# A change to a kernel

A Trainium2 kernel in Tile. Each change is traced through the code before it is run; then its result is given, and at the end why.

## The inputs

From the reference program:

~~~python
kernel_name = 'mk_adj_seq_d2_adj_512_4fa527'
~~~

The reference program's inputs, by name, type and shape:

~~~text
x: float32 [2708, 512]
adj: int32 [2708, 2708]
L0_gnn_Wq: float32 [512, 512]
L0_gnn_bq: float32 [512]
L0_gnn_Wk: float32 [512, 512]
L0_gnn_bk: float32 [512]
L0_gnn_Wv: float32 [512, 512]
L0_gnn_bv: float32 [512]
L0_gnn_Wo: float32 [512, 512]
L0_gnn_bo: float32 [512]
L0_gnn_W1: float32 [2048, 512]
L0_gnn_b1: float32 [2048]
L0_gnn_W2: float32 [512, 2048]
L0_gnn_b2: float32 [512]
L0_gnn_ln1_g: float32 [512]
L0_gnn_ln1_b: float32 [512]
L0_gnn_ln2_g: float32 [512]
L0_gnn_ln2_b: float32 [512]
L1_gnn_Wq: float32 [512, 512]
L1_gnn_bq: float32 [512]
L1_gnn_Wk: float32 [512, 512]
L1_gnn_bk: float32 [512]
L1_gnn_Wv: float32 [512, 512]
L1_gnn_bv: float32 [512]
L1_gnn_Wo: float32 [512, 512]
L1_gnn_bo: float32 [512]
L1_gnn_W1: float32 [2048, 512]
L1_gnn_b1: float32 [2048]
L1_gnn_W2: float32 [512, 2048]
L1_gnn_b2: float32 [512]
L1_gnn_ln1_g: float32 [512]
L1_gnn_ln1_b: float32 [512]
L1_gnn_ln2_g: float32 [512]
L1_gnn_ln2_b: float32 [512]
~~~

## The kernel

This version passes the check below. Parts that the changes do not touch are left out, as marked.

~~~python
from contextlib import ExitStack
import concourse.bass as bass
import concourse.tile as tile
from concourse import mybir
from concourse.masks import make_identity
from concourse._compat import with_exitstack
F32 = mybir.dt.float32
I32 = mybir.dt.int32
U16 = mybir.dt.uint16
BF16 = mybir.dt.bfloat16
AF = mybir.ActivationFunctionType
ALU = mybir.AluOpType
AX = mybir.AxisListType
PSUM = bass.MemoryType.PSUM
DRAM = bass.MemoryType.DRAM
P = 128
DM = 512
NH = 8
DK = DM // NH
FF = 2048
NC = DM // P
NP = NH // 2
NFC = FF // P
TB = 512
KB = 512
EPS = 1e-5
NEG = -1.0e9
LOWEST = -3.0e38
SAFE = 60.0
LIST = 24
SEG = 247
CAPS = (22, 14, 13, 12, 12, 11, 11, 10, 10, 9, 9, 9, 9, 8, 8, 8, 7, 7, 7, 6, 5, 3)
SLOTS = 2
# ... lines 34 to 40 stand in the diff
OWN = 11
EARLY = 3
PACE = (0.62, 0.72)
@with_exitstack
def by_rows(ctx: ExitStack, tc: tile.TileContext, x, xT, adj, layers, out):
    nc = tc.nc
    N = x.shape[0]
    NT = (N + P - 1) // P
    NKB = (N + KB - 1) // KB
    blocks = [(b, min(TB, N - b)) for b in range(0, N, TB)]
    const = ctx.enter_context(tc.tile_pool(name="const", bufs=1))
    big = ctx.enter_context(tc.tile_pool(name="big", bufs=1))
    dram = ctx.enter_context(tc.tile_pool(name="dram", bufs=1, space=DRAM))
    ident = const.tile([P, P], F32, name="ident")
    make_identity(nc, ident)
    mhalf = const.tile([P, 1], F32, name="mhalf")
    nc.gpsimd.memset(mhalf, -0.5)
    qT_d = dram.tile([DM, N], F32, name="qT_d")
    cT_d = dram.tile([DM, N], F32, name="cT_d")
    x1_d = dram.tile([N, DM], F32, name="x1_d")
    x1T_d = dram.tile([DM, N], F32, name="x1T_d")
    def chunked(ap):
        return ap.rearrange("(c p) n -> p c n", p=P)
# ... lines 64 to 67 left out
    def project(w, srcT):
        kT = big.tile([P, NP, N], F32, tag="kT", name="kT")
        v = big.tile([P, NT, DM], F32, tag="v", name="v")
        with tc.tile_pool(name="pw", bufs=1) as pw, tc.tile_pool(
            name="px", bufs=3
        ) as px, tc.tile_pool(name="pp", bufs=4, space=PSUM) as pp:
            xs = {}
            def load(i):
                b, bw = blocks[i]
# ... lines 77 to 80 left out
            for n in ("Wk", "Wq", "Wv"):
                wt[n] = pw.tile([P, NC, DM], F32, tag=n, name=n)
                nc.sync.dma_start(out=wt[n], in_=chunked(w[n]))
            bk = pw.tile([P, NC], F32, name="bk")
            nc.sync.dma_start(out=bk, in_=w["bk"])
            bq = pw.tile([P, NC], F32, name="bq")
            nc.sync.dma_start(out=bq, in_=w["bq"])
            bv = spread(pw, w["bv"], "bv")
            for i, (b, bw) in enumerate(blocks):
                if i + 1 < len(blocks):
                    load(i + 1)
                xg = xs.pop(i)
                for m in range(NC):
                    ps = pp.tile([P, TB], F32, tag="ps", name="ps")
                    for c in range(NC):
                        nc.tensor.matmul(
                            ps[:, :bw],
                            wt["Wk"][:, c, m * P : (m + 1) * P],
# ... lines 99 to 102 left out
                    nc.scalar.activation(
                        kT[:, m, b : b + bw], ps[:, :bw], AF.Identity, bias=bk[:, m : m + 1]
                    )
                qs = px.tile([P, NC, TB], F32, tag="qs", name="qs", bufs=2)
                for m in range(NC):
                    ps = pp.tile([P, TB], F32, tag="ps", name="ps")
                    for c in range(NC):
                        nc.tensor.matmul(
                            ps[:, :bw],
                            wt["Wq"][:, c, m * P : (m + 1) * P],
# ... lines 113 to 116 left out
                    nc.vector.tensor_scalar(
                        qs[:, m, :bw], ps[:, :bw], bq[:, m : m + 1], DK**-0.5, ALU.add, ALU.mult
                    )
                nc.gpsimd.dma_start(out=chunked(qT_d)[:, :, b : b + bw], in_=qs[:, :, :bw])
                for t0 in range(0, bw, P):
                    r = min(P, bw - t0)
                    ps = pp.tile([P, TB], F32, tag="ps", name="ps")
                    for c in range(NC):
                        nc.tensor.matmul(
                            ps[:r, :DM],
                            xg[:, c, t0 : t0 + r],
                            wt["Wv"][:, c, :],
# ... lines 129 to 133 left out
    def attend(kT, v):
        with tc.tile_pool(name="aq", bufs=2) as aq, tc.tile_pool(
            name="am", bufs=2
        ) as am, tc.tile_pool(name="asc", bufs=4) as asc, tc.tile_pool(
            name="apt", bufs=6
        ) as apt, tc.tile_pool(name="asm", bufs=4) as asm, tc.tile_pool(
            name="ps_s", bufs=2, space=PSUM
        ) as ps_s, tc.tile_pool(name="ps_t", bufs=2, space=PSUM) as ps_t, tc.tile_pool(
            name="ps_c", bufs=2, space=PSUM
        ) as ps_c:
# ... lines 144 to 158 left out
            def scores(t, j):
                r = min(P, N - t * P)
                qt, mk = ready[t]
                s = [asc.tile([P, NT * P], F32, tag="s", name="s") for _ in range(2)]
# ... lines 163 to 165 left out
                for c in range(NKB):
                    k0, kw = c * KB, min(KB, N - c * KB)
                    ps = ps_s.tile([P, 2, KB], F32, tag="ps", name="ps")
                    for a in range(2):
                        hd = slice(a * DK, (a + 1) * DK)
# ... lines 171 to 177 left out
                    for a in range(2):
                        nc.vector.tensor_tensor_reduce(
# ... lines 180 to 182 left out
                            scale=1.0,
# ... lines 184 to 201 left out
                rb = asm.tile([P, 2, DK], F32, tag="rb", name="rb")
                nc.vector.tensor_copy(rb[:r], ri[:r].unsqueeze(2).to_broadcast([r, 2, DK]))
                return s, rb
            def weigh(t, j, s, rb, ct):
# ... lines 206 to 208 left out
                def flip(g):
                    pts = []
                    n = min(4, NT - g)
                    for a in range(2):
# ... lines 213 to 224 left out
                        pts.append(pt)
                    return g, n, pts
                def add(g, n, pts):
                    for i in range(n):
                        kt = g + i
                        kw = min(P, N - kt * P)
                        for a in range(2):
                            h = 2 * j + a
                            nc.tensor.matmul(
                                cp[a * DK : (a + 1) * DK, :r],
                                v[:kw, kt, h * DK : (h + 1) * DK],
# ... lines 236 to 247 left out
                for g in range(0, NT, 4):
                    now = flip(g)
                    if before is not None:
                        add(*before)
                    before = now
# ... lines 253 to 256 left out
            def finish(t, j, s, rb, ct):
                weigh(t, j, s, rb, ct)
                if j == NP - 1:
                    q0, r = t * P, min(P, N - t * P)
                    nc.gpsimd.dma_start(out=chunked(cT_d)[:, :, q0 : q0 + r], in_=ct[:, :, :r])
            prepare(0)
            pending = None
            for t in range(NT):
                ct = aq.tile([P, NP, P], F32, tag="ct", name="ct")
                for j in range(NP):
                    sr = scores(t, j)
                    if pending is not None:
                        finish(*pending)
# ... lines 270 to 272 left out
            finish(*pending)
    def feed_forward(w, src, dst, dstT):
        w1 = big.tile([P, NC, FF], F32, tag="kT", name="w1")
        w2 = big.tile([P, NFC, DM], F32, tag="v", name="w2")
        with tc.tile_pool(name="fw", bufs=1) as fw, tc.tile_pool(
            name="fx", bufs=2
        ) as fx, tc.tile_pool(name="fh", bufs=NFC) as fh, tc.tile_pool(
            name="fs", bufs=4
        ) as fs, tc.tile_pool(name="ps_o", bufs=2, space=PSUM) as ps_o, tc.tile_pool(
            name="ps_t", bufs=2, space=PSUM
        ) as ps_t, tc.tile_pool(name="ps_f", bufs=3, space=PSUM) as ps_f:
# ... lines 284 to 288 left out
            b1 = fw.tile([P, NFC], F32, name="b1")
            nc.sync.dma_start(out=b1, in_=w["b1"])
            inputs = {}
            def load(i):
                b, bw = blocks[i]
# ... lines 294 to 296 left out
                for t0 in range(0, bw, P):
# ... lines 298 to 301 left out
                    xs.append(xt)
                inputs[i] = (cg, xs)
            load(0)
            for f in range(0, FF, DM):
                nc.sync.dma_start(out=w1[:, :, f : f + DM], in_=chunked(w["W1"])[:, :, f : f + DM])
            for f in range(0, NFC, 4):
                nc.sync.dma_start(
                    out=w2[:, f : f + 4, :], in_=chunked(w["W2"])[:, f : f + 4, :]
# ... lines 310 to 327 left out
            def flip(z, r, to, t0):
# ... lines 329 to 331 left out
                nc.scalar.copy(to[:, :, t0 : t0 + r], tp[:, :, :r])
            def after_attention(i):
                b, bw = blocks[i]
                cg, xs = inputs.pop(i)
                hs = []
                for n, t0 in enumerate(range(0, bw, P)):
# ... lines 338 to 350 left out
                    hs.append(h)
                return hs
            def turn(i, hs):
                b, bw = blocks[i]
                hT = fx.tile([P, NC, TB], F32, tag="hT", name="hT")
                for n, t0 in enumerate(range(0, bw, P)):
# ... lines 357 to 360 left out
            def hidden(i, hT):
                b, bw = blocks[i]
                fts = []
                for f in range(NFC):
                    ps = ps_f.tile([P, TB], F32, tag="pf", name="pf")
                    for c in range(NC):
                        nc.tensor.matmul(
                            ps[:, :bw],
                            w1[:, c, f * P : (f + 1) * P],
# ... lines 370 to 374 left out
                    nc.scalar.activation(ft[:, :bw], ps[:, :bw], AF.Relu, bias=b1[:, f : f + 1])
                    fts.append(ft)
                return fts
            def finish(i, hs, fts):
                b, bw = blocks[i]
                oT = None
                if dstT is not None:
                    oT = fx.tile([P, NC, TB], F32, tag="cg", name="oT")
                for n, t0 in enumerate(range(0, bw, P)):
                    r = min(P, bw - t0)
                    ps = ps_o.tile([P, DM], F32, tag="po", name="po")
                    for f in range(NFC):
                        nc.tensor.matmul(
                            ps[:r],
                            fts[f][:, t0 : t0 + r],
                            w2[:, f, :],
                            start=(f == 0),
                            stop=(f == NFC - 1),
                        )
                    z = fs.tile([P, DM], F32, tag="z", name="z", bufs=3)
                    nc.vector.tensor_tensor(z[:r], ps[:r], hs[n][:r], ALU.add)
                    norm(z, r, g2, e2)
                    nc.gpsimd.dma_start(out=dst[b + t0 : b + t0 + r, :], in_=z[:r])
                    if oT is not None:
                        flip(z, r, oT, t0)
                if oT is not None:
                    nc.gpsimd.dma_start(out=chunked(dstT)[:, :, b : b + bw], in_=oT[:, :, :bw])
            hs = after_attention(0)
            hT = turn(0, hs)
            for i in range(len(blocks)):
                more = i + 1 < len(blocks)
# ... lines 406 to 409 left out
                if more:
                    hT = turn(i + 1, hs_next)
                finish(i, hs, fts)
                if more:
                    hs = hs_next
    for n, w in enumerate(layers):
        last = n == len(layers) - 1
        kT, v = project(w, xT if n == 0 else x1T_d)
        attend(kT, v)
        feed_forward(w, x if n == 0 else x1_d, out if last else x1_d, None if last else x1T_d)
@with_exitstack
def by_edges(ctx: ExitStack, tc: tile.TileContext, x, xT, adj, layers, out, good):
    nc = tc.nc
    N = x.shape[0]
    NT = (N + P - 1) // P
    LW = N - (NT - 1) * P
    NL = len(layers)
# ... lines 427 to 434 left out
    dram = ctx.enter_context(tc.tile_pool(name="dram", bufs=1, space=DRAM))
    wts = ctx.enter_context(tc.tile_pool(name="wts", bufs=1))
    rows = ctx.enter_context(tc.tile_pool(name="rows", bufs=1))
    small = ctx.enter_context(tc.tile_pool(name="small", bufs=4))
    dn = ctx.enter_context(tc.tile_pool(name="dn", bufs=2))
# ... lines 440 to 442 left out
    own = {}
    at = None
# ... lines 445 to 458 left out
    zT_d = [None] + [dram.tile([NT, P, NC, P], F32, name=f"zT_d{n}") for n in range(1, NL)]
# ... lines 460 to 463 left out
    def matrix(w, name, tag):
        src = chunked(w[name])
        t = wts.tile([P, src.shape[1], src.shape[2]], F32, tag=tag, name=tag)
        k = max(1, src.shape[1] // 4)
        for c in range(0, src.shape[1], k):
            nc.sync.dma_start(out=t[:, c : c + k, :], in_=src[:, c : c + k, :])
        return t
# ... lines 471 to 474 left out
    def given_column(w, name):
        t = small.tile([P, NC], F32, tag=name, name=name, bufs=1)
        nc.sync.dma_start(out=t, in_=w[name])
        return t
    def turned_row(col, name, scale):
        t = rows.tile([P, DM], F32, tag=name, name=name)
        dg = dn.tile([P, NC, P], F32, tag="row", name="dg", bufs=3)
        for c in range(NC):
            nc.vector.tensor_scalar(
                dg[:, c, :], ident, col[:, c : c + 1], scale, ALU.mult, ALU.mult
            )
        yield t
        pr = ps.tile([P, DM], F32, tag="g", name="pr")
        for c in range(NC):
            nc.tensor.matmul(pr[:, c * P : (c + 1) * P], ones, dg[:, c, :], start=True, stop=True)
        nc.vector.tensor_copy(t, pr)
# ... lines 491 to 495 left out
    def finish(steps):
        for _ in steps:
            pass
    def column(w, name):
        t = small.tile([P, NC], F32, tag=name, name=name, bufs=1)
# ... lines 501 to 504 left out
    def lists_of(pa):
# ... lines 506 to 558 left out
        def kept():
            t, tops = full.pop(0)
            nc.gpsimd.tensor_copy(eighth[: size(t), t, :], tops[: size(t), :, 7])
        def lists(t):
            q0, r = t * P, size(t)
            aj = pa.tile([P, N], I32, tag="aj", name="aj")
            if len(full) > 1:
                kept()
# ... lines 567 to 573 left out
            for k, (m, mw) in enumerate(parts):
                nc.vector.max(out=tops[:r, k, :], in_=code[:r, m : m + mw])
            full.append((t, tops))
# ... lines 577 to 588 left out
        def counted():
            while full:
                kept()
# ... lines 592 to 627 left out
            while step < LIST:
                nxt = pa.tile([P, LIST], F32, tag=f"run{k}", name=f"run{k}", bufs=1)
                nc.vector.tensor_copy(nxt[:, :step], run[:, :step])
                nc.vector.tensor_tensor(
                    nxt[:, step:], run[:, step:], run[:, : LIST - step], ALU.add
                )
                run, step, k = nxt, 2 * step, k + 1
# ... lines 635 to 642 left out
        def ranked(hot, before, half):
            at = pa.tile([P, NT], F32, tag="at", name="at", bufs=1)
            for h in range(2):
# ... lines 646 to 668 left out
                nc.vector.tensor_reduce(at[:, ts], hot[:, ts, :], AX.X, ALU.add)
            ranks = pa.tile([P, NT], I32, tag="ranks", name="ranks", bufs=1)
            nc.vector.tensor_copy(ranks, at)
            moved = []
            for t in range(NT):
# ... lines 674 to 680 left out
                    oob_is_err=False,
                )
                tc.declare_no_dep(move.ins, group="moved", reason="no two tokens have one rank")
                tc.add_to_no_dep_group("moved", move.ins)
                moved.append(move)
            back = nc.gpsimd.dma_start(
                out=new[:, : NT - 1, :],
                in_=rec_d[: (NT - 1) * P, :].rearrange("(g p) c -> p g c", p=P),
            )
            rest = nc.gpsimd.dma_start(out=new[:LW, NT - 1, :], in_=rec_d[(NT - 1) * P :, :])
            for load in (back, rest):
                for move in moved:
                    tc.add_manual_dep(
                        load.ins,
                        move.ins.name,
                        mybir.DependencyInfo(
                            mybir.DependencyClass.Sync, mybir.DependencyReason.DATA
                        ),
                        reason="every list is in its place",
                    )
            nc.gpsimd.tensor_copy(ident_i, new[:, :, LIST])
        def listed():
# ... lines 703 to 709 stand in the diff
            b = i % XBS * XB
            bw = min(XB, N - b)
            t = wts.tile([P, NC, XB], F32, tag=f"w1_{5 + i % 3}", name="xg")
            nc.sync.dma_start(out=t[:, :, :bw], in_=chunked(xT)[:, :, b : b + bw])
            xg.append(t)
        def tokens(t, again):
            i, c0 = t * P // XB, t * P % XB
            if c0 == 0 and len(xg) < 2 * XBS:
                load()
            xs = xg[i + again * XBS]
            return lambda c: xs[:, c, c0 : c0 + size(t)]
        cols = given_column(w, "bq"), given_column(w, "bk")
        load()
        wk = matrix(w, "Wk", "wk")
        turning = turned_row(cols[1], "bk", 1.0)
        bk = next(turning)
        finish(turning)
        wv = matrix(w, "Wv", "wv")
        pa = tc.tile_pool(name="pa", bufs=2)
        lists, counted, ranked, listed = lists_of(pa.__enter__())
        done, before = 0, None
        for t in range(NT):
            r = size(t)
            xs = tokens(t, 0)
            kv = wts.tile([P, 2 * DM], F32, tag=f"w2_{5 + t % 3}", name="kvs")
            k = project(xs, r, wk, "k")
            nc.vector.tensor_tensor(kv[:r, :DM], k[:r], bk[:r], ALU.add)
            v = project(xs, r, wv, "v")
            nc.scalar.copy(kv[:r, DM:], v[:r])
            if before:
                nc.scalar.dma_start(**before)
            before = dict(out=kv_d[0][t * P : t * P + r, :], in_=kv[:r])
            if t == 0:
                load()
            while done < min(NT, 1 + LEAD * t):
                lists(done)
# ... lines 746 to 751 stand in the diff
                wq = matrix(w, "Wq", "wq")
                turning = turned_row(cols[0], "bq", DK**-0.5)
                bq = next(turning)
                finish(turning)
        nc.scalar.dma_start(**before)
        return bq, wq, listed, pa, tokens
    def first_queries(bq, wq, listed, pa, tokens, meanwhile):
        nonlocal at
        xrs = [own_rows(g) for g in blocks[0]]
        made = []
        def written():
            t, qs = made.pop(0)
            if t + 2 < NT:
                out = q_d[0][t * P : (t + 2) * P, :].rearrange("(two p) c -> p two c", p=P)
                nc.sync.dma_start(out=out, in_=qs)
                return
            for i in range(2):
                r = size(t + i)
                nc.sync.dma_start(out=q_d[0][(t + i) * P : (t + i) * P + r, :], in_=qs[:r, i])
        for t in range(NT):
            r = size(t)
            q = project(tokens(t, 1), r, wq, "q")
            if t % 2 == 0:
                qs = wts.tile([P, 2, DM], F32, tag=f"w2_{5 + t // 2 % 3}", name="qs")
                made.append((t, qs))
            nc.vector.scalar_tensor_tensor(
                qs[:r, t % 2], q[:r], DK**-0.5, bq[:r], ALU.mult, ALU.add
            )
            if len(made) > 2:
                written()
            if t == OWN - 1:
# ... lines 783 to 794 stand in the diff
            written()
    def own_rows(g):
        r = size(g)
        xr = dn.tile([P, DM], F32, tag="row", name="xr", bufs=3)
        gather(xr[:r], x, ident_i[:r, g : g + 1])
        return xr
    def turned_own(g, xr):
# ... lines 802 to 816 stand in the diff
        longer, most, least = sc[:, :NT], sc[:, NT : NT + 1], sc[:, NT + 1 : NT + 3]
        nc.vector.memset(least, 0.0)
        for g in range(NT):
            nc.gpsimd.tensor_copy(longer[:, g : g + 1], minus[:, g, CAPS[g] : CAPS[g] + 1])
        nc.vector.tensor_reduce(most, longer, AX.X, ALU.max)
        nc.vector.tensor_scalar(flags[:, 1:2], most, 0.0, None, ALU.is_lt)
        nc.vector.tensor_reduce(least[:, 0:1], minus[:, : NT - 1, 0], AX.X, ALU.min)
        nc.vector.tensor_copy(least[:LW, 1:2], minus[:LW, NT - 1, 0:1])
        nc.vector.tensor_scalar(flags[:, 2:4], least, 0.0, None, ALU.is_equal)
    def fetch(n, to, table, g):
        r = size(g)
        if n == 0:
            gather(to[:r], table, ident_i[:r, g : g + 1])
        else:
            nc.sync.dma_start(out=to[:r], in_=table[g * P : g * P + r, :])
    def gather(to, table, s):
        nc.gpsimd.indirect_dma_start(
            out=to,
            out_offset=None,
            in_=table[:, :],
            in_offset=bass.IndirectOffsetOnAxis(ap=s, axis=0),
            bounds_check=N - 1,
            oob_is_err=False,
        )
    def asked(n, g):
        r = size(g)
        if g in own:
            return own.pop(g)
        q = at.tile([P, DM], F32, tag="q", name="q", bufs=QB)
        if n == 0 and g not in blocks[1]:
            gather(q[:r], q_d[0], ident_i[:r, g : g + 1])
        else:
            table = q_own if n == 0 else q_d[n]
            nc.sync.dma_start(out=q[:r], in_=table[g * P : g * P + r, :])
        return q
# ... lines 852 to 856 left out
    class Tile:
        def __init__(self, g, q):
            self.g, self.r, self.q = g, size(g), q
            self.sc = at.tile([P, LIST, NH], F32, tag="sc", name="sc", bufs=2)
            self.p = at.tile([P, LIST, NH], F32, tag="p", name="p", bufs=2)
            self.acc = None
        def weights(self, kv, s0, c):
            r = self.r
            nc.vector.tensor_tensor(
                kv[:r, :c, :DM],
                kv[:r, :c, :DM],
# ... lines 868 to 870 left out
            nc.vector.tensor_reduce(
                self.sc[:r, s0 : s0 + c, :],
                kv[:r, :c, :DM].rearrange("p s (h d) -> p s h d", d=DK),
# ... lines 874 to 876 left out
        def weigh(self, kv, s0, c):
            r, g, p = self.r, self.g, self.p
            if s0 == 0:
                self.acc = at.tile([P, SLOTS, DM], F32, tag="acc", name="acc", bufs=2)
# ... lines 881 to 885 left out
            to = self.acc[:r] if s0 == 0 else kv[:r, :, DM:]
            for i in range(1, c):
                for h in range(NH):
                    hd = slice(h * DK, (h + 1) * DK)
                    nc.scalar.activation(
                        to[:, i, hd],
                        kv[:r, i, DM + h * DK : DM + (h + 1) * DK],
                        AF.Copy,
                        scale=p[:r, s0 + i, h : h + 1],
                    )
            nc.vector.tensor_tensor(
                to[:, 0, :].rearrange("p (h d) -> p h d", d=DK),
                kv[:r, 0, DM:].rearrange("p (h d) -> p h d", d=DK),
                p[:r, s0, :].unsqueeze(2).to_broadcast([r, NH, DK]),
                ALU.mult,
            )
            if s0:
                nc.vector.tensor_tensor(
                    self.acc[:r, :c, :], self.acc[:r, :c, :], kv[:r, :c, DM:], ALU.add
                )
        def sums(self, peak):
            r, g, S, acc, wide = self.r, self.g, CAPS[self.g], self.acc, self.wide
            while wide > 1:
# ... lines 909 to 920 left out
            su = small.tile([P, NH], F32, tag="su", name="su")
# ... lines 922 to 926 left out
        def divided(self):
            r = self.r
            cx = at.tile([P, DM], F32, tag="cx", name="cx", bufs=CXB)
            for h in range(NH):
                hd = slice(h * DK, (h + 1) * DK)
                nc.scalar.activation(
                    cx[:r, hd], self.acc[:r, 0, hd], AF.Copy, scale=self.su[:r, h : h + 1]
                )
            return cx
    def loads(n):
        ready = []
        for g, s0, c in (chunk for g in order for chunk in chunks_of(g)):
            r = size(g)
            kv = at.tile([P, SLOTS, 2 * DM], F32, tag="kv", name="kv", bufs=KVB)
            for s in range(s0, s0 + c):
                gather(kv[:r, s - s0, :], kv_d[n], idx[:r, g, s : s + 1])
            ready.append(kv)
            if len(ready) > EARLY:
                yield ready.pop(0)
        yield from ready
    def norm(z, r, gain, shift):
        st = small.tile([P, 6], F32, tag="st", name="st")
        nc.vector.bn_stats(st[:r], z[:r])
        mv = small.tile([P, 2], F32, tag="mv", name="mv")
        nc.vector.bn_aggr(mv[:r], st[:r])
        va = small.tile([P, 1], F32, tag="va", name="va")
        nc.vector.tensor_scalar(va[:r], mv[:r, 1:2], EPS, None, ALU.add)
        rd = small.tile([P, 1], F32, tag="rd", name="rd")
# ... lines 955 to 957 left out
        )
        nc.vector.scalar_tensor_tensor(z[:r], z[:r], rd[:r], shift[:r], ALU.mult, ALU.add)
    def flip(z, r, to, shift=None):
        tp = ps.tile([P, NC, P], F32, tag="g", name="tp")
        for c in range(NC):
            nc.tensor.transpose(tp[:, c, :r], z[:r, c * P : (c + 1) * P], ident[:r, :r])
        if shift is None:
            nc.scalar.copy(to, tp[:, :, :r])
            return
        for c in range(NC):
            nc.scalar.activation(
                to[:, c, :], tp[:, c, :r], AF.Identity, bias=shift[:, c : c + 1]
            )
    class Layer:
        def __init__(self, n, w):
            self.n, self.w, self.w1, self.w2, self.due = n, w, [], [], None
        def load_first(self):
            w = self.w
            self.wo = matrix(w, "Wo", "wo")
            self.bv = column(w, "bv")
            if self.n == 0:
                self.bo = row(w, "bo")
# ... lines 980 to 986 stand in the diff
            nc.sync.dma_start(
                out=t, in_=chunked(self.w["W1"])[:, :, 2 * P * j : 2 * P * (j + 1)]
            )
            self.w1.append(t)
        def load_w2(self, j):
            t = wts.tile([P, 2, DM], F32, tag=f"w2_{j}", name="w2")
            nc.sync.dma_start(out=t, in_=chunked(self.w["W2"])[:, 2 * j : 2 * j + 2, :])
            self.w2.append(t)
        def load_second(self, temp):
            w = self.w
            def sum_of(one, tag, other):
                t, u = row(w, one, tag), temp()
                nc.sync.dma_start(out=u, in_=other.to_broadcast([P, DM]))
                nc.vector.tensor_tensor(t, t, u, ALU.add)
                return t
            self.e1b2 = sum_of("ln1_b", "e1b2", w["b2"])
            self.g2 = row(w, "ln2_g")
            if self.n == NL - 1:
                self.e2 = row(w, "ln2_b", "e2")
            else:
                self.e2 = sum_of("ln2_b", "e2", layers[self.n + 1]["bo"])
        def load_next(self):
            nxt = layers[self.n + 1]
# ... lines 1010 to 1017 stand in the diff
            for i, g in enumerate(tiles):
# ... lines 1019 to 1030 stand in the diff
            r = size(g)
            q = project(lambda c: zT[:, c, :r], r, self.wq, "q")
            qs = dn.tile([P, DM], F32, tag="row", name="qs", bufs=3)
            nc.vector.scalar_tensor_tensor(
                qs[:r], q[:r], DK**-0.5, self.bq[:r], ALU.mult, ALU.add
            )
            self.kept()
            self.due = (g, qs)
        def kept(self):
            if self.due:
                g, qs = self.due
                r = size(g)
                nc.sync.dma_start(out=q_d[self.n][g * P : g * P + r, :], in_=qs[:r])
            self.due = None
        def attended(self, block, got):
            cTs, hs = [], []
            for g in block:
                r = size(g)
                cx = got.pop(g)
                cT = dn.tile([P, NC, P], F32, tag="cT", name="cT", bufs=3)
                flip(cx, r, cT[:, :, :r], self.bv)
                xb = dn.tile([P, DM], F32, tag="row", name="xb", bufs=3)
                fetch(self.n, xb, x if self.n == 0 else xb_d[self.n], g)
                cTs.append((g, r, cT, xb))
            yield
            for g, r, cT, xb in cTs:
                o = project(lambda c: cT[:, c, :r], r, self.wo, "o")
                h = dn.tile([P, DM], F32, tag="h", name="h", bufs=4)
# ... lines 1059 to 1062 left out
                hs.append(h)
                yield
            yield hs
        def turned(self, block, hs):
            hT = dn.tile([P, NC, 2 * P], F32, tag="hT", name="hT", bufs=1)
            c0 = 0
            for g, h in zip(block, hs):
# ... lines 1070 to 1073 left out
        def feed_forward(self, block, hs, hT):
            w = sum(size(g) for g in block)
            accs = [ps_a.tile([P, DM], F32, tag=f"a{i}", name=f"a{i}") for i in range(len(block))]
            fts = []
            def second(f):
                c0 = 0
                for g, a in zip(block, accs):
                    r = size(g)
                    nc.tensor.matmul(
                        a[:r],
                        fts[f][:, c0 : c0 + r],
                        self.w2[f // 2][:, f % 2, :],
                        start=(f == 0),
                        stop=(f == NFC - 1),
                    )
                    c0 += r
            for f in range(NFC):
                pf = ps_f.tile([P, 2 * P], F32, tag="f", name="pf")
                for c in range(NC):
                    nc.tensor.matmul(
                        pf[:, :w],
                        self.w1[f // 2][:, c, f % 2 * P : f % 2 * P + P],
# ... lines 1096 to 1099 left out
                ft = dn.tile([P, 2 * P], F32, tag="ft", name="ft", bufs=4)
                nc.scalar.activation(ft[:, :w], pf[:, :w], AF.Relu, bias=self.b1[:, f : f + 1])
                fts.append(ft)
                if f > 1:
                    second(f - 2)
                yield None
            second(NFC - 2)
            second(NFC - 1)
            zs = []
            for g, a, h in zip(block, accs, hs):
# ... lines 1110 to 1122 left out
                zs.append(z)
            yield zs
        def keys_values(self, block, zs):
            n = self.n + 1
            kvs = at.tile([P, SLOTS, 2 * DM], F32, tag="kv", name="kvs", bufs=KVB)
            zTs = []
            for g, z in zip(block, zs):
                r = size(g)
                zT = dn.tile([P, NC, P], F32, tag="cT", name="zT", bufs=3)
                if r < P:
                    nc.gpsimd.memset(zT, 0.0)
                flip(z, r, zT[:, :, :r], self.nbo)
                zTs.append(zT)
            yield
            for i, (g, z, zT) in enumerate(zip(block, zs, zTs)):
                r = size(g)
                kv = kvs[:, i, :]
                k = project(lambda c: zT[:, c, :r], r, self.kv[0], "k")
                nc.vector.tensor_tensor(kv[:r, :DM], k[:r], self.bk[:r], ALU.add)
                v = project(lambda c: zT[:, c, :r], r, self.kv[1], "v")
                nc.scalar.copy(kv[:r, DM:], v[:r])
                nc.sync.dma_start(out=zT_d[n][g], in_=zT)
                nc.sync.dma_start(out=xb_d[n][g * P : g * P + r, :], in_=z[:r])
                yield
            for i, g in enumerate(block):
# ... lines 1148 to 1151 left out
                    in_=kvs[:r, i, :],
                    in_offset=None,
                    bounds_check=N - 1,
                    oob_is_err=False,
                )
            yield
    now = Layer(0, layers[0])
    blocks = [(NT - 1, NT - 2)] + [
        (i, NT - 3 - i) for i in (*range(5, 8), *range(5), *range(8, NT // 2 - 1))
    ]
    NB = len(blocks)
    order = [g for block in blocks for g in block]
    def attend(n, got):
        peak = small.tile([P, NT], F32, tag="peak", name="peak", bufs=1)
        nc.vector.memset(peak, 0.0)
        loaded = loads(n)
        steps = [(g, s0, c, i) for g in order for i, (_, s0, c) in enumerate(chunks_of(g))]
        kv = next(loaded)
        yield 0.0
        q = asked(n, order[0])
        done = []
        for k in range(len(steps) + 3):
            if k < len(steps):
                g, s0, c, i = steps[k]
                if i == 0:
                    t = Tile(g, q)
                    at_g = order.index(g)
                    q = asked(n, order[at_g + 1]) if at_g + 1 < NT else None
                if k > 0:
                    kv = next(loaded)
                t.weights(kv, s0, c)
                done.append((t, kv, s0, c, i + 1 == len(chunks_of(g))))
            if 0 < k <= len(steps):
                t1, kv, s0, c, _ = done[k - 1]
                t1.weigh(kv, s0, c)
            if 1 < k <= len(steps) + 1 and done[k - 2][-1]:
                done[k - 2][0].sums(peak)
            if k > 2 and done[k - 3][-1]:
                t3 = done[k - 3][0]
                got[t3.g] = t3.divided()
            yield steps[k][2] / SLOTS if k < len(steps) else 0.5
        nc.vector.tensor_reduce(flags[:, 4 + n : 5 + n], peak, AX.X, ALU.max)
        nc.vector.tensor_scalar(
            flags[:, 4 + n : 5 + n], flags[:, 4 + n : 5 + n], SAFE, None, ALU.is_le
        )
    credit = 0.0
    def advance(more):
        nonlocal credit
        credit = min(credit + more, 1.5)
        while credit > 0 and len(got) < CXB - 1:
            cost = next(ahead, None)
            if cost is None:
                break
            credit -= cost
    def through(k):
        while blocks[k][-1] not in got:
            next(ahead)
# ... lines 1209 to 1221 stand in the diff
            through(0)
            early[0] = now.attended(blocks[0], got)
            next(early[0])
        if t == NT - 3:
            for _ in blocks[0]:
                next(early[0])
# ... lines 1228 to 1236 stand in the diff
    behind, pool = None, []
    for n in range(NL):
# ... lines 1239 to 1253 stand in the diff
            for _ in blocks[0]:
                next(early[n])
            finish(streamed)
        *_, hs = early[n]
        hT = now.turned(blocks[0], hs)
        turning = projecting = None
        for k, block in enumerate(blocks):
            more = k + 1 < NB
            asking = iter(())
            if n > 0 and k + AHEAD < NB:
                asking = now.queries(blocks[k + AHEAD])
            pace = 1.1 if k == 0 else PACE[n]
            for f, zs in enumerate(now.feed_forward(block, hs, hT)):
                if f == NFC:
                    break
                if f in (5, 6) and behind:
                    next(behind)
                    if f == 6:
                        for _ in behind:
                            advance(1.0)
                        behind = None
                if more and f == 10:
                    through(k + 1)
                    projecting = now.attended(blocks[k + 1], got)
                    next(projecting)
                if more and f == 11:
# ... lines 1280 to 1302 stand in the diff
                        if f > 2:
                            nxt.load_w2(f // 2 - 1)
                    if f == 6:
                        nxt.load_first()
                    if f in (7, 9):
                        pool += nxt.preloaded(blocks[f - 7] + blocks[f - 6])
            if not last:
                behind = now.keys_values(block, zs)
            if more:
                hs = hs_next
        finish(ahead)
        if last:
            checked()
        else:
            nxt.wq = now.wq
# ... lines 1318 to 1328 stand in the diff
    pr = ps.tile([P, DM], F32, tag="g", name="pr")
    nc.tensor.matmul(pr[:1, :1], ones[:, :1], held, start=True, stop=True)
    nc.vector.tensor_copy(good, pr[:1, :1])
def gnn_transformer(tc: tile.TileContext, x, xT, adj, layers, out):
    nc = tc.nc
    with tc.tile_pool(name="result", bufs=1) as result:
        good = result.tile([1, 1], F32, name="good")
        by_edges(tc, x, xT, adj, layers, out, good)
        redo = result.tile([1, 1], I32, name="redo")
        nc.vector.tensor_scalar(redo, good, P - 0.5, None, ALU.is_lt)
        again = nc.values_load(redo[0:1, 0:1], min_val=0, max_val=1)
        with tc.If(again > 0):
            by_rows(tc, x, xT, adj, layers, out)
_MATRICES = ("Wq", "Wk", "Wv", "Wo", "W1", "W2")
_COLUMNS = ("bq", "bk", "b1")
_ROWS = ("bv", "bo", "b2", "ln1_g", "ln1_b", "ln2_g", "ln2_b")
def kernel(**inputs):
    import numpy as _np
    import concourse.bacc as _bacc
    import concourse.tile as _tile
    from concourse import mybir as _mybir
    from concourse.bass_utils import run_bass_kernel_spmd as _run
# ... lines 1351 to 1359 left out
    layers = []
    for n in range(2):
        w = {}
        for k in _MATRICES:
            w[k] = given(f"in_{n}_{k}", _np.asarray(inputs[f"L{n}_gnn_{k}"]).T)
        for k in _COLUMNS:
            w[k] = given(f"in_{n}_{k}", _np.asarray(inputs[f"L{n}_gnn_{k}"]).reshape(-1, 128).T)
        for k in _ROWS:
            w[k] = given(f"in_{n}_{k}", _np.asarray(inputs[f"L{n}_gnn_{k}"]).reshape(1, -1))
        layers.append(w)
    out = nc.dram_tensor("out_0", x.shape, _mybir.dt.float32, kind="ExternalOutput").ap()
    with _tile.TileContext(nc) as tc:
        gnn_transformer(tc, xa, xTa, adj, layers, out)
    r = _run(nc, [arrays], core_ids=[0])
    return r.results[0]["out_0"]
~~~

## The check

Each version is built for the chip and then run in the instruction-level simulator with its race detector on. The run must end, and the outputs must be finite and agree with the reference within bounds. A version can fail by a data race, a semaphore race, a deadlock, NaN or inf, wrong values, a read of memory that it has not written, or a refusal by the build. The simulator fills memory that was never written with NaN and refuses most reads of bytes that still belong to an earlier tile. Tile gives a tile its slot at its first write; tiles of one tag take their slots in the order in which the code first writes them, while other ready work may be reordered; a deadlock over slots is found when the kernel is built.

## Change 1, to the kernel above

~~~diff
--- before.py
+++ after.py
@@ -34,7 +34,7 @@
 QB = 3
 KVB = 5
 CXB = 3
-AHEAD = 7
+AHEAD = 8
 XB, XBS = 256, 11
 LEAD = 1.3
 QT = 6
@@ -703,7 +703,7 @@
             nc.vector.tensor_scalar(idx, new[:, :, :LIST], 1.0, 1.0, ALU.max, ALU.subtract)
             nc.vector.tensor_scalar(minus, new[:, :, :LIST], 0.0, NEG, ALU.is_equal, ALU.mult)
         return lists, counted, ranked, listed
-    def first(w):
+    def first(w, meanwhile):
         xg = []
         def load():
             i = len(xg)
@@ -746,6 +746,7 @@
                 done += 1
                 if done == NT:
                     counts = counted()
+            meanwhile(t)
             if t == NT - 2:
                 ranked(*counts)
             if t == QT:
@@ -783,12 +784,16 @@
                 listed()
                 pa.__exit__(None, None, None)
                 at = ctx.enter_context(tc.tile_pool(name="at", bufs=2))
+                for g in blocks[0]:
+                    own[g] = at.tile([P, DM], F32, tag="q", name="q", bufs=QB)
+                to = dict(own)
                 next(ahead)
             if t in (OWN, OWN + 2):
                 k = (t - OWN) // 2
                 zTs = [turned_own(g, xr) for g, xr in zip(blocks[k], xrs)]
                 for g, xr, zT in zip(blocks[k], xrs, zTs):
-                    own_query(g, k, xr, zT, bq, wq)
+                    own_query(g, zT, to.get(g, xr), bq, wq)
+                    advance(0.5)
                 xrs = [own_rows(g) for g in blocks[1]] if k == 0 else []
             meanwhile(t)
         while made:
@@ -802,15 +807,12 @@
         zT = dn.tile([P, NC, P], F32, tag="cT", name="zT", bufs=3)
         flip(xr, size(g), zT[:, :, : size(g)])
         return zT
-    def own_query(g, k, xr, zT, bq, wq):
+    def own_query(g, zT, to, bq, wq):
         r = size(g)
         q = project(lambda c: zT[:, c, :r], r, wq, "q")
-        to = xr if k else at.tile([P, DM], F32, tag="q", name="q", bufs=QB)
         nc.vector.scalar_tensor_tensor(to[:r], q[:r], DK**-0.5, bq[:r], ALU.mult, ALU.add)
-        if k:
+        if g in blocks[1]:
             nc.sync.dma_start(out=q_own[g * P : g * P + r, :], in_=to[:r])
-        else:
-            own[g] = to
     def checked():
         sc = at.tile([P, LIST, NH], F32, tag="sc", name="checks", bufs=2)
         sc = sc.rearrange("p s h -> p (s h)")
@@ -980,7 +982,7 @@
             self.g1 = row(w, "ln1_g")
             self.nb2 = column(w, "b2")
             nc.vector.tensor_scalar(self.nb2, self.nb2, -1.0, None, ALU.mult)
-            self.b1 = small.tile([P, NFC], F32, tag="b1", name="b1", bufs=1)
+            self.b1 = small.tile([P, NFC], F32, tag="b1", name="b1", bufs=2)
             nc.sync.dma_start(out=self.b1, in_=w["b1"])
         def load_w1(self, j):
             t = wts.tile([P, NC, 2 * P], F32, tag=f"w1_{j}", name="w1")
@@ -1010,8 +1012,6 @@
             self.cols = given_column(nxt, "bq"), given_column(nxt, "bk")
             self.nbo = column(nxt, "bo")
             nc.vector.tensor_scalar(self.nbo, self.nbo, -1.0, None, ALU.mult)
-            self.kv = [matrix(nxt, k, k.lower()) for k in ("Wk", "Wv")]
-            self.wq = matrix(nxt, "Wq", "wq")
         def preloaded(self, tiles):
             both = at.tile([P, SLOTS, 2 * DM], F32, tag="kv", name="zTs", bufs=KVB)
             both = both.rearrange("p s (two c t) -> p (s two) c t", two=2, t=P)
@@ -1019,12 +1019,15 @@
                 nc.sync.dma_start(out=both[:, i], in_=zT_d[self.n][g])
             return [(g, both[:, i]) for i, g in enumerate(tiles)]
         def queries(self, tiles):
-            for i, g in enumerate(tiles):
-                zT = dn.tile([P, NC, P], F32, tag="cT", name="zT", bufs=3)
-                nc.sync.dma_start(out=zT, in_=zT_d[self.n][g])
+            zTs = []
+            for i in range(len(tiles) + 1):
+                while len(zTs) < min(i + 2, len(tiles)):
+                    zT = dn.tile([P, NC, P], F32, tag="cT", name="zT", bufs=3)
+                    nc.sync.dma_start(out=zT, in_=zT_d[self.n][tiles[len(zTs)]])
+                    zTs.append(zT)
                 yield
-                self.query(g, zT)
-                yield
+                if i < len(tiles):
+                    self.query(tiles[i], zTs[i])
             self.kept()
             yield
         def query(self, g, zT):
@@ -1209,13 +1212,15 @@
     got = {}
     ahead = attend(0, got)
     early = {}
-    def meanwhile(t):
-        if t == 1:
+    def beside_keys(t):
+        if t == NT - 10:
             now.load_first()
-        if t == 3:
+        if t == NT - 8:
             now.load_second(temp)
-        if t > 3 and len(now.w2) < 5:
-            (now.load_w2 if len(now.w2) < len(now.w1) else now.load_w1)(len(now.w2))
+        if t > NT - 8 and len(now.w2) < 5:
+            now.load_w1(len(now.w1))
+            now.load_w2(len(now.w2))
+    def beside_queries(t):
         if t > OWN:
             advance(1.0 if t < NT - 4 else 0.6)
         if t == NT - 4:
@@ -1228,9 +1233,9 @@
     def temp():
         return dn.tile([P, DM], F32, tag="h", name="temp", bufs=4)
     with tc.manual_schedule(engines={mybir.EngineType.Pool}):
-        made = first(layers[0])
+        made = first(layers[0], beside_keys)
         with tc.manual_schedule(engines={mybir.EngineType.DVE}):
-            first_queries(*made, meanwhile)
+            first_queries(*made, beside_queries)
     for j in range(len(now.w1), NFC // 2):
         now.load_w1(j)
         now.load_w2(j)
@@ -1239,15 +1244,17 @@
         last = n == NL - 1
         nxt = None if last else Layer(n + 1, layers[n + 1])
         if n > 0:
+            streamed = now.queries([g for block in blocks[4:AHEAD] for g in block])
+            next(streamed)
             while pool:
                 now.query(*pool.pop(0))
             got = {}
             ahead = attend(n, got)
             next(ahead)
-            now.kept()
             through(0)
-            streamed = now.queries([g for block in blocks[4:AHEAD] for g in block])
-            for _ in range(2 * (2 * (AHEAD - 4) - 2)):
+            now.load_second(temp)
+            now.load_w2(NFC // 2 - 1)
+            for _ in range(2 * (AHEAD - 4) - 2):
                 next(streamed)
             early[n] = now.attended(blocks[0], got)
             next(early[n])
@@ -1280,23 +1287,26 @@
                     for hs_next in projecting:
                         advance(0.5)
                 advance(pace)
-                if f in (0, 2, 4, 7, 9):
+                if f in (0, 3, 7, 9):
                     next(asking, None)
                 if more and f == NFC - 1:
                     finish(asking)
                     hT = now.turned(blocks[k + 1], hs_next)
-                if k == 0 and not last:
-                    if f == 1:
+                if not last:
+                    if (k, f) == (0, 10):
                         now.load_next()
-                    if f == 8:
-                        turning = [
-                            turned_row(now.cols[1], "bk", 1.0),
-                            turned_row(now.cols[0], "bq", DK**-0.5),
-                        ]
-                        now.bk, nxt.bq = [next(turn) for turn in turning]
-                    if f == 12:
-                        for turn in turning:
-                            finish(turn)
+                        now.kv = [matrix(nxt.w, "Wk", "wk")]
+                    if (k, f) == (0, 14):
+                        now.kv.append(matrix(nxt.w, "Wv", "wv"))
+                    if (k, f) == (3, 2):
+                        now.wq = matrix(nxt.w, "Wq", "wq")
+                    if f == 1 and k in (1, 3):
+                        i, name, scale = (1, "bk", 1.0) if k == 1 else (0, "bq", DK**-0.5)
+                        turning = turned_row(now.cols[i], name, scale)
+                        rows_of = now if k == 1 else nxt
+                        setattr(rows_of, name, next(turning))
+                    if f == 3 and k in (1, 3):
+                        finish(turning)
                 if not last and not more:
                     if f % 2:
                         nxt.load_w1(f // 2)
@@ -1318,11 +1328,10 @@
             for _ in range(2):
                 nxt.query(*pool.pop(0))
             nxt.kept()
-            own[order[0]] = asked(n + 1, order[0])
+            for g in order[:2]:
+                own[g] = asked(n + 1, g)
             finish(behind)
             behind = None
-            nxt.load_second(temp)
-            nxt.load_w2(NFC // 2 - 1)
             now = nxt
     held = small.tile([P, 1], F32, tag="held", name="held", bufs=1)
     nc.vector.tensor_reduce(held, flags, AX.X, ALU.min)
~~~

### Trace

1. Hunks, in order.
- `AHEAD` 7→8: which query blocks are streamed.
- `first(w, meanwhile)` calls `meanwhile(t)` beside the keys.
- At `t == OWN - 1`, two "q" tiles (`QB = 3`) are made for `blocks[0]`. `own` and `to` hold both.
- `own_query` takes its destination, and `advance(0.5)` follows each call.
- `own_query` writes `q_own` only for `g in blocks[1]`.
- "b1" goes to two bufs.
- The Wk/Wv/Wq loads leave `load_next`.
- `queries` prefetches into "cT" (bufs=3) with fewer yields.
- `meanwhile` splits into `beside_keys` and `beside_queries`.
- In layer 1, `streamed` starts before the pool queries, and `load_second` and the last `load_w2` move there.
- `asking` is stepped at f 0, 3, 7, 9, and matrices and turned rows move to k 0, 1, 3.
- `own` is preset for `order[:2]`.

2. Sizes. `CAPS` has 22 entries and `XBS * XB` = 2816, so NT = 22. The blocks are (21,20), (5,14), (6,13), (7,12), (0,19), (1,18), (2,17), (3,16), (4,15), (8,11), (9,10). NB = 11 and `order` starts 21, 20, 5, 14. `OWN` = 11.

3. `own` handed out early. At t = 10, `next(ahead)` runs `attend` to `yield 0.0`, before `q = asked(n, order[0])`. At t = 11, `own_query(21, ...)` writes tile 21's q on DVE, then `advance(0.5)` runs. Could the step read q of 20 unwritten? Step k = 0 makes `Tile(21, q)` and pops `own[20]` only as a handle. `to = dict(own)` still gives `own_query(20, ...)` that same tile. Tile 20's `weights` come at k = 2, later. Closed by `to.get(g, xr)`.

4. Credit by hand. It starts at 0.0.
- t = 11, after tile 21: credit is 0.5. `next(ahead)` runs k = 0 with c = 2 at cost 1.0, leaving -0.5.
- t = 11, after tile 20: credit is 0.0, and `while credit > 0` does not enter.
- `beside_queries(11)`: `if t > OWN` is false.
- t = 12: `advance(1.0 if t < NT - 4 else 0.6)` gives 1.0. Tile 21 has `CAPS[21]` = 3 slots, so k = 1 has c = 1 at cost 0.5, leaving 0.5. The loop goes on to k = 2.
`chunks_of` is left out, but kv has `SLOTS` = 2, so tile 21 needs at least two chunks. With two, their total cost is 1.5, below the budget of 2.0 reached by t = 12, in either split.

5. What k = 2 does. g = 20 and i = 0, so `q = asked(n, order[at_g + 1])` asks for `order[2]` = 5. Tile 5 is not in `own`. The test `n == 0 and g not in blocks[1]` is false because `blocks[1]` = (5, 14). So `table = q_own`, and `nc.sync.dma_start(out=q[:r], in_=table[g * P : g * P + r, :])` reads rows 640 to 767 of `q_own` at t = 12.

6. Who wrote those rows? The only printed writer is `nc.sync.dma_start(out=q_own[...], in_=to[:r])` in `own_query`. It runs for `blocks[1]` when `t in (OWN, OWN + 2)` gives k = 1, which is t = 13. At t = 11 only 21 and 20 pass, and `if g in blocks[1]` writes nothing for them. The read is therefore written in the code before the first write. A later write cannot be its producer; it can only be ordered behind the read.

7. Is the old count consistent with passing? Before, t = 12 had credit 1.0 and ran only k = 0, leaving 0. At t = 13 both `own_query` calls came first, then k = 1 and k = 2 asked for tile 5. The order held by one step. The two added half credits, 1.0 in all, remove it.

8. First-layer loads. `beside_keys` acts at t = 12 (`load_first`), t = 14 (`load_second`), and t = 15 to 19 (five `load_w1`/`load_w2` pairs, j = 0 to 4). The streamed x tiles use "w1_5" to "w1_7" and the kv and query tiles use "w2_5" to "w2_7", so the tags stay apart. The loop `for j in range(len(now.w1), NFC // 2)` completes j = 5 to 7.

9. Moved weights. `now.kv` gets Wk at (0,10) and Wv at (0,14). The first `behind` projection is reached at k = 1, f = 6. `now.bk` is named at (1,1) and finished at (1,3), also before f = 6. Wq is loaded at (3,2), `nxt.bq` is finished at (3,3), and `nxt.wq = now.wq` follows the loop. All are written before their readers. `load_next` at f = 10 sets `cols` and `nbo` before k = 1.

10. "cT" in layer 1. `streamed` has 8 tiles. One early `next` loads zT0 and zT1. Six more run queries 0 to 5 and load through zT7, so zT6 and zT7 are still unread. `attended(blocks[0], got)` then flips into two more "cT" tiles. The first takes zT5's slot, and the second needs the slot of zT6, of zT7 or of the first.

11. Can query 6 go ahead? It comes in `finish(streamed)`, after both `o` projections. If `project` takes its PSUM from tag "g", its tile may not be first written before the second `o` tile. That tile waits for the second cT; if the second cT had to wait for query 6, this would be a cycle. The body of `project` is left out, so this is a likely second fault and not a proven one.

12. `asking` inside the loop. f = 0 loads two zTs, f = 3 and f = 7 run the two queries, and f = 9 runs `kept`. Both "cT" tiles have been read before `attended` at f = 10. With `AHEAD` = 8, k = 0 to 2 cover blocks 8 to 10, the pool covers 0 to 3 and `streamed` covers 4 to 7, so every query tile is made once.

13. Weighing. The printed lines place the read of `q_own` for tile 5 one trip before its only writer, on every schedule, and it comes early in the kernel. The layer-1 slot cycle rests on a hidden tag and lies much later in the code, though a build-time search could report it before simulation. The forecast is a read of never-written DRAM, with a deadlock as the main alternative.

Verdict before the run: it reads memory that it has not written, or goes out of bounds (chance of passing: 6 in 100).

### Result

The version produced NaN or inf.

~~~text
NonfiniteError: q_own_105 has 65536 nan elements, 100%
~~~

## Trying a fix

Steps 5 and 6 found it: the 65536 NaN elements are tile 5's 128 × 512 block of `q_own`. The added half credits carry `advance` to k = 2 at t = 12. The cure keeps them and starts the per-trip credit after trip 12.

~~~diff
--- before.py
+++ after.py
@@ -1222,5 +1222,5 @@
             now.load_w2(len(now.w2))
     def beside_queries(t):
-        if t > OWN:
+        if t > OWN + 1:
             advance(1.0 if t < NT - 4 else 0.6)
         if t == NT - 4:
~~~

Credit through t = 12 is 1.0, below the 1.5 that k = 0 and k = 1 cost, so k = 2 cannot run before tile 5's write at t = 13. The first `q_d[0]` gather, at k = 11, still falls after the loop. Step 11's cycle seems unlikely: this version was built and reached simulation. Faults later in layer 1, hidden behind the early stop, remain the main risk. Chance of passing: 80 in 100.

The patched version passed the check.

The run confirms that withholding credit at t = 12 puts tile 5's load behind its store and that no later fault shows in this check; the patched version was not run on a chip. The patch cures the fault. It keeps both `advance(0.5)` calls and gives up the 1.0 credit of trip 12. The forecast's k = 11 rests on the left-out `chunks_of`. With full chunks of two slots, "still" holds against the kernel before the change but not against change 1. There the same count, with the cap of 1.5 and the stop at two entries in `got`, runs k = 11 in trip 21, before the last two `written()` calls store rows of `q_d[0]`. The patch puts that gather behind those stores as well.

## Why change 1 failed

The deciding rule comes from the code and the check: a load takes its data only from writes traced earlier, and memory that was never written holds NaN. Before the change, only the credit count protected these lines: both stores for `blocks[1]` were traced ahead of the step that asked for tile 5. A chip (not run) would be harmed too: tile 5's queries would be whatever HBM held, and passing the printed test of `peak` against `SAFE` would not show that they are right.

The trace in hindsight. The trace reached the real cause before the run. Steps 4 to 6 decided it, and their costs, rows and trip numbers hold on a recount, as does the old order in step 7. Step 4 covered the left-out `chunks_of` by trying either split. Step 11 called a "cT" slot cycle a likely second fault, resting on the left-out body of `project`, and that guess was wrong. The patched version keeps those lines, builds and passes, so no such cycle stops it.

To carry over. When a change adds or moves calls to a credit-paced generator, or alters their credit, recount the credit trip by trip to the end of the loop. Check that every DRAM row that the kernel itself must write has its store traced before the resumed step that loads it.
